# A change to a kernel

A Trainium2 kernel in Tile. Each change is traced through the code before it is run; then its result is given, and at the end why.

## The inputs

From the reference program:

~~~python
kernel_name = 'mk_seq_postln_d1_jaxref_r8_41ce86'
_drawn_inputs = setup_inputs
def setup_inputs(seed: int=0):
    np.random.seed(seed)
    _w = jnp.asarray
    def _L0_attn_setup():
        import jax, jax.numpy as jnp
        import numpy as np
        HEADS = 16
        DIM_HEAD = 64
        B, T, C = (4, 256, 128)
        def apply_rope(x):
            d = x.shape[-1]
            seq_len = x.shape[1]
            inv_freq = 1.0 / 10000.0 ** (jnp.arange(0, d, 2, dtype=jnp.float32) / d)
            pos = jnp.arange(seq_len, dtype=jnp.float32)
            ang = pos[:, None] * inv_freq[None, :]
            sin = jnp.sin(ang)[None]
            cos = jnp.cos(ang)[None]
            x1, x2 = (x[..., 0::2], x[..., 1::2])
            rot = jnp.stack([x1 * cos - x2 * sin, x1 * sin + x2 * cos], axis=-1)
            return rot.reshape(x.shape)
        key = jax.random.key(seed)
        ks = jax.random.split(key, 6)
        inner = HEADS * DIM_HEAD
        w = 0.02
        return {'x': jax.random.normal(ks[0], (B, T, C), dtype=jnp.float32), 'Wq': jax.random.normal(ks[1], (C, inner), dtype=jnp.float32) * w, 'Wk': jax.random.normal(ks[2], (C, inner), dtype=jnp.float32) * w, 'Wv': jax.random.normal(ks[3], (C, inner), dtype=jnp.float32) * w, 'Wo': jax.random.normal(ks[4], (inner, C), dtype=jnp.float32) * w, 'bo': jnp.zeros((C,), dtype=jnp.float32)}
    _L0_attn_in = _L0_attn_setup()
    def _L0_ffn_setup():
        import jax, jax.numpy as jnp
        import numpy as np
        B, S, H, E, K, I = (4, 256, 128, 8, 2, 512)
        GATE_EPS = 1e-06
        LN_EPS = 1e-05
        key = jax.random.key(seed)
        k0, k1, k2, k3 = jax.random.split(key, 4)
        x = jax.random.normal(k0, (B, S, H), jnp.float32)
        gate_w = jax.random.normal(k1, (E, H), jnp.float32) * np.float32(np.sqrt(2.0 / (H + E)))
        expert_bias = jnp.zeros((E,), jnp.float32)
        w_up = jax.random.normal(k2, (E, I, H), jnp.float32) * np.float32(np.sqrt(2.0 / (H + I)))
        w_down = jax.random.normal(k3, (E, H, I), jnp.float32) * np.float32(np.sqrt(2.0 / (H + I)))
        return {'x': x, 'gate_w': gate_w, 'expert_bias': expert_bias, 'w_up': w_up, 'w_down': w_down}
    _L0_ffn_in = _L0_ffn_setup()
    _d = {'L0_attn_x': _L0_attn_in['x'], 'L0_attn_Wq': _L0_attn_in['Wq'], 'L0_attn_Wk': _L0_attn_in['Wk'], 'L0_attn_Wv': _L0_attn_in['Wv'], 'L0_attn_Wo': _L0_attn_in['Wo'], 'L0_attn_bo': _L0_attn_in['bo'], 'L0_ffn_gate_w': _L0_ffn_in['gate_w'], 'L0_ffn_expert_bias': _L0_ffn_in['expert_bias'], 'L0_ffn_w_up': _L0_ffn_in['w_up'], 'L0_ffn_w_down': _L0_ffn_in['w_down']}
    _x0 = _d['L0_attn_x']
    _d['L0_attn_x'] = jax.random.normal(jax.random.fold_in(jax.random.key(seed), 1), (8, 512, 128), dtype=_x0.dtype)
    del _x0
    return _d
def setup_inputs(seed=0):
    import zlib
    import numpy as np
    out = dict(_drawn_inputs(seed))
    spreads = {'L0_attn_bo': (0.0, 0.1), 'L0_ffn_expert_bias': (0.0, 0.1)}
    factors = {'L0_attn_Wq': 8.0, 'L0_attn_Wk': 8.0}
    for name, (base, spread) in spreads.items():
        noise = np.random.default_rng([zlib.crc32(name.encode()), seed]).standard_normal(out[name].shape)
        drawn = base * np.exp(spread * noise) if base else spread * noise
        out[name] = jnp.asarray(drawn.astype(out[name].dtype))
    for name, factor in factors.items():
        out[name] = (out[name] * factor).astype(out[name].dtype)
    return out
~~~

## The kernel

This version passes the check below. Parts that the changes do not touch are left out, as marked.

~~~python
from contextlib import ExitStack
import numpy as np
import concourse.bass as bass
import concourse.tile as tile
from concourse import mybir
from concourse._compat import with_exitstack
from concourse.bass import IndirectOffsetOnAxis
from concourse.masks import make_identity
F32 = mybir.dt.float32
F16 = mybir.dt.float16
BF16 = mybir.dt.bfloat16
I32 = mybir.dt.int32
U32 = mybir.dt.uint32
AF = mybir.ActivationFunctionType
ALU = mybir.AluOpType
AX = mybir.AxisListType
P = 128
B, T, C = 8, 512, 128
NT = T // P
HEADS, HD = 16, 64
INNER = HEADS * HD
NPAIR = HEADS // 2
E, I, K = 8, 512, 2
NI = I // P
TOK = B * T
SX = 16.0
SW = 1024.0
SQ = 8.0
SO = 64.0
MS = 16.0
# ... lines 31 to 38 stand in the diff
    shape = list(ap.shape)
    shape.insert(axis, n)
    return ap.unsqueeze(axis).to_broadcast(shape)
@with_exitstack
def moe_transformer_kernel(ctx: ExitStack, tc: tile.TileContext, x, xT, wq, wk, wv, wo, bo, gwT, ebias, wuT, wdT, ropec, ropes, out, dbg=None):
    nc = tc.nc
    PS = bass.MemoryType.PSUM
    cpool = ctx.enter_context(tc.tile_pool(name="cpool", bufs=1))
    dpool = ctx.enter_context(tc.tile_pool(name="dpool", bufs=1, space=bass.MemoryType.DRAM))
    ident = cpool.tile([P, P], F32, tag="ident", name="ident")
    make_identity(nc, ident)
    cosT = cpool.tile([P, T], F32, tag="cosT", name="cosT")
    sinT = cpool.tile([P, T], F32, tag="sinT", name="sinT")
    nc.sync.dma_start(cosT, ropec)
    nc.sync.dma_start(sinT, ropes)
    cmask = cpool.tile([P, T], F32, tag="cmask", name="cmask")
    nc.gpsimd.memset(cmask, 0.0)
    nc.gpsimd.affine_select(
        cmask[:, T - P :], cmask[:, T - P :], pattern=[[-1, P]], compare_op=ALU.is_ge, fill=-1.0e30, base=0, channel_multiplier=1
    )
    triu = cpool.tile([P, P], BF16, tag="triu", name="triu")
    nc.gpsimd.memset(triu, 1.0)
    nc.gpsimd.affine_select(triu, triu, pattern=[[1, P]], compare_op=ALU.is_gt, fill=0.0, base=0, channel_multiplier=-1)
    ones16 = cpool.tile([P, P], BF16, tag="ones16", name="ones16")
    nc.gpsimd.memset(ones16, 1.0)
    iota8 = cpool.tile([P, E], F32, tag="iota8", name="iota8")
    nc.gpsimd.iota(iota8, pattern=[[1, E]], base=0, channel_multiplier=0, allow_small_or_imprecise_dtypes=True)
    toki = cpool.tile([P, B * NT], F32, tag="toki", name="toki")
    nc.gpsimd.iota(toki, pattern=[[P * K, B * NT]], base=0, channel_multiplier=K, allow_small_or_imprecise_dtypes=True)
    gw = cpool.tile([P, E], F32, tag="gw", name="gw")
    nc.sync.dma_start(gw, gwT)
    eb_b = cpool.tile([P, E], F32, tag="eb_b", name="eb_b")
    nc.sync.dma_start(eb_b, ebias.unsqueeze(0).to_broadcast([P, E]))
    wts = cpool.tile([P, B * NT, K], F32, tag="wts", name="wts")
    base = cpool.tile([P, E], F32, tag="base", name="base")
    nc.vector.memset(base, 0.0)
    Dbuf = dpool.tile([E * CAP, DW], F16, tag="Dbuf", name="Dbuf")
    Zbuf = dpool.tile([TOK * K + NTILE * P, C], F32, tag="Zbuf", name="Zbuf")
    W16 = dpool.tile([E, P, 4 * I], F16, tag="W16", name="W16")
    fill = cpool.tile([P, DW], F16, tag="fill", name="fill")
    nc.vector.memset(fill, 0.0)
    for e in range(E):
        nc.scalar.dma_start(Dbuf[e * CAP : e * CAP + P, :], fill)
    ident16 = cpool.tile([P, P], F16, tag="ident16", name="ident16")
    nc.vector.tensor_copy(ident16, ident)
    identb = cpool.tile([P, P], F16, tag="identb", name="identb")
    nc.vector.tensor_scalar_mul(identb, ident, BIG)
    dmask = cpool.tile([P, P], F16, tag="dmask", name="dmask")
    nc.gpsimd.memset(dmask, 0.0)
    nc.gpsimd.affine_select(dmask, dmask, pattern=[[1, P]], compare_op=ALU.is_ge, fill=-60000.0, base=0, channel_multiplier=-1)
    mhalf = cpool.tile([P, 4 * NT], F32, tag="mhalf", name="mhalf")
    nc.gpsimd.memset(mhalf, -0.5)
    X1 = dpool.tile([TOK, C], F32, tag="X1", name="X1")
    bo_b = cpool.tile([P, C], F32, tag="bo_b", name="bo_b")
    nc.sync.dma_start(bo_b, bo.unsqueeze(0).to_broadcast([P, C]))
    wqkv_h = cpool.tile([P, 3, INNER], F16, tag="wqkv_h", name="wqkv_h")
    wqkv_l = cpool.tile([P, 3, INNER], F16, tag="wqkv_l", name="wqkv_l")
    wo_h = cpool.tile([P, NPAIR, C], F16, tag="wo_h", name="wo_h")
    wo_l = cpool.tile([P, NPAIR, C], F16, tag="wo_l", name="wo_l")
    attn = ctx.enter_context(ExitStack())
    stage = attn.enter_context(tc.tile_pool(name="stage", bufs=2))
    p2 = attn.enter_context(tc.tile_pool(name="p2", bufs=2))
    psp = attn.enter_context(tc.tile_pool(name="psp", bufs=2, space=PS))
    def split(dst_h, dst_l, src, scale):
        nc.scalar.activation(dst_h, src, AF.Copy, scale=scale)
        nc.vector.scalar_tensor_tensor(dst_l, src, scale, dst_h, ALU.mult, ALU.subtract)
    for i, w in enumerate((wq, wk, wv)):
        for hf in range(2):
            cs = slice(hf * T, hf * T + T)
            st = stage.tile([P, T], F32, tag="st", name="st")
            nc.sync.dma_start(st, w[:, cs])
            split(wqkv_h[:, i, cs], wqkv_l[:, i, cs], st, SW)
    for hf in range(2):
# ... lines 112 to 128 stand in the diff
        st = stage.tile([P, T], F32, tag="st", name="st")
        nc.sync.dma_start(st, xT[:, b * T : b * T + T])
# ... lines 131 to 272 stand in the diff
        for t in range(NT):
            nc.vector.bn_stats(st6[:, t], src[:, t])
            nc.vector.bn_aggr(mv[:, t], st6[:, t])
        rs = p2.tile([P, NT], F32, tag="rs" + tag, name="rs")
        ve = p2.tile([P, NT], F32, tag="ve" + tag, name="ve")
        nt = p2.tile([P, NT], F32, tag="nt" + tag, name="nt")
        nc.vector.tensor_scalar_add(ve, mv[:, :, 1], 1e-5)
        nc.gpsimd.tensor_tensor(rs, ve, mhalf[:, 0:NT], ALU.pow)
        nc.vector.tensor_tensor(nt, rs, rs, ALU.mult)
        nc.vector.scalar_tensor_tensor(nt, nt, -0.5, ve, ALU.mult, ALU.mult)
# ... lines 283 to 306 stand in the diff
        nc.sync.dma_start(st[:, 1], wdT[:, e].rearrange("p b c -> p (b c)"))
# ... lines 308 to 313 stand in the diff
        nc.vector.tensor_scalar_mul(D[:, :, 0:C], xb, SX)
        nc.vector.scalar_tensor_tensor(D[:, :, C : 2 * C], xb, SX, D[:, :, 0:C], ALU.mult, ALU.subtract)
        pt = psp.tile([P, NT, P], F32, tag="proj", name="pt")
        for t in range(NT):
# ... lines 318 to 328 stand in the diff
            nc.vector.max(m8[:, t], L[:, t])
            nc.vector.max_index(i8[:, t], m8[:, t], L[:, t])
# ... lines 331 to 336 stand in the diff
        nc.vector.tensor_tensor(den, ex[:, :, 0], ex[:, :, 1], ALU.add)
        nc.vector.scalar_tensor_tensor(den, z, 1e-6, den, ALU.mult, ALU.add)
        nc.vector.reciprocal(den, den)
        nc.vector.tensor_tensor(wts[:, b * NT : b * NT + NT], ex[:, :, 0:K], bc(den, 2, K), ALU.mult)
        ef = p2.tile([P, NT, K], F32, tag="ef", name="ef")
        nc.vector.tensor_copy(ef, i8[:, :, 0:K])
# ... lines 343 to 348 stand in the diff
        nc.vector.tensor_tensor(Cc, O[:, :, 0], O[:, :, 1], ALU.add)
        pk = psp.tile([P, NT + 1, E], F32, tag="proj", name="pk")
        for t in range(NT + 1):
            for t2 in range(t):
# ... lines 353 to 358 stand in the diff
        nc.vector.tensor_tensor(base, pk[:, NT], base, ALU.add)
        nc.vector.tensor_tensor(O, O, bc(rk, 2, K), ALU.mult)
        sl = p2.tile([P, NT, K], F32, tag="sl", name="sl")
        nc.vector.tensor_reduce(sl, O, AX.X, ALU.add)
        si = p2.tile([P, NT, K], I32, tag="si", name="si")
        nc.vector.tensor_copy(si, sl)
        for t in range(NT):
            for k in range(K):
                nc.gpsimd.indirect_dma_start(
# ... lines 368 to 390 stand in the diff
    mps = ctx.enter_context(tc.tile_pool(name="mps", bufs=2, space=PS))
    def tt(name, shape=(NTILE,), dt=F32):
        return tpool.tile([P, *shape], dt, tag=name, name=name)
    V = nc.vector
    i128 = tt("i128", (32 * (CAP // 4096) or CAP // P,))
    NB_ = CAP // P
    nc.gpsimd.iota(i128, pattern=[[P, NB_]], base=0, channel_multiplier=0, allow_small_or_imprecise_dtypes=True)
    jt, pj, dum = tt("jt"), tt("pj"), tt("dum")
    nc.gpsimd.iota(jt, pattern=[[1, NTILE]], base=0, channel_multiplier=0, allow_small_or_imprecise_dtypes=True)
    nc.gpsimd.iota(pj, pattern=[[0, NTILE]], base=0, channel_multiplier=1, allow_small_or_imprecise_dtypes=True)
    nc.gpsimd.iota(dum, pattern=[[P, NTILE]], base=TOK * K, channel_multiplier=1, allow_small_or_imprecise_dtypes=True)
    big = tt("big", (E, NB_))
    V.tensor_tensor(big, bc(base, 2, NB_), bc(i128, 1, E), ALU.is_gt)
    tl, ci, ce = tt("tl", (E,)), tt("ci", (E,)), tt("ce", (E,))
    V.tensor_reduce(tl, big, AX.X, ALU.add)
    V.tensor_copy(ci[:, 0:1], tl[:, 0:1])
    for e in range(1, E):
        V.tensor_tensor(ci[:, e : e + 1], ci[:, e - 1 : e], tl[:, e : e + 1], ALU.add)
    V.tensor_tensor(ce, ci, tl, ALU.subtract)
    lastt = tt("lastt", (1,))
    V.tensor_scalar_add(lastt, ci[:, E - 1 : E], -1.0)
    jj, over = tt("jj"), tt("over")
    V.tensor_scalar(jj, jt, lastt, None, ALU.min)
    V.tensor_scalar(over, jt, lastt, 1.0e6, ALU.is_gt, ALU.mult)
    G = tt("G", (NTILE, E))
    ex_, nj, cj = tt("ex_"), tt("nj"), tt("cj")
    V.tensor_tensor(G, bc(jj, 2, E), bc(ci, 1, NTILE), ALU.is_ge)
    V.tensor_reduce(ex_, G, AX.X, ALU.add)
    V.tensor_tensor(G, bc(ex_, 2, E), bc(iota8, 1, NTILE), ALU.is_equal)
    G2 = tt("G2", (NTILE, E))
    V.tensor_tensor(G2, G, bc(base, 1, NTILE), ALU.mult)
    V.tensor_reduce(nj, G2, AX.X, ALU.add)
    V.tensor_tensor(G2, G, bc(ce, 1, NTILE), ALU.mult)
    V.tensor_reduce(cj, G2, AX.X, ALU.add)
    thr, s0, r, val = tt("thr"), tt("s0"), tt("r"), tt("val")
    V.tensor_tensor(thr, jj, cj, ALU.subtract)
    V.tensor_scalar_mul(thr, thr, float(P))
    V.tensor_scalar_add(s0, nj, -float(P))
    V.tensor_tensor(s0, s0, thr, ALU.min)
    V.tensor_scalar_max(s0, s0, 0.0)
    V.tensor_tensor(r, s0, pj, ALU.add)
    V.tensor_tensor(thr, thr, over, ALU.add)
    V.tensor_tensor(thr, r, thr, ALU.is_ge)
    V.tensor_tensor(val, r, nj, ALU.is_lt)
    V.tensor_tensor(val, val, thr, ALU.mult)
    V.scalar_tensor_tensor(s0, ex_, float(CAP), s0, ALU.mult, ALU.add)
    ti = tt("ti", (NTILE, 2), I32)
    V.tensor_copy(ti[:, :, 0], s0)
    V.tensor_copy(ti[:, :, 1], ex_)
    SP = [mybir.EngineType.SP]
    why = "the table is built in range on the chip"
    for j in range(NTILE):
        row = nc.values_load(ti[0:1, j, 0:1], engines=SP, min_val=0, max_val=E * CAP - P, skip_runtime_bounds_check_because=why)
        ei = nc.values_load(ti[0:1, j, 1:2], engines=SP, min_val=0, max_val=E - 1, skip_runtime_bounds_check_because=why)
        Dt = mpool.tile([P, DW], F16, tag="Dt", name=f"Dt{j}")
        nc.sync.dma_start(Dt, Dbuf[bass.ds(row, P), :])
        w = mpool.tile([P, 2, 2, I], F16, tag="w", name=f"w{j}")
        nc.sync.dma_start(w.rearrange("p a b c -> p (a b c)"), W16[bass.ds(ei, 1)].rearrange("e p c -> p (e c)"))
        meta = Dt[:, 2 * C :].bitcast(F32)
        ia = mpool.tile([P, 1], F32, tag="ia", name="ia")
        ii = mpool.tile([P, 1], I32, tag="ii", name="ii")
        V.scalar_tensor_tensor(ia, meta[:, 1:2], ex_[:, j : j + 1], meta[:, 0:1], ALU.not_equal, ALU.add)
        V.scalar_tensor_tensor(ia, ia, dum[:, j : j + 1], val[:, j : j + 1], ALU.subtract, ALU.mult)
        V.tensor_tensor(ii, ia, dum[:, j : j + 1], ALU.add)
        pt = mps.tile([P, 2, P], F16, tag="pt", name="pt")
        for i in range(2):
            nc.tensor.transpose(pt[:, i], Dt[:, i * C : i * C + C], ident16)
        xt = mpool.tile([P, 2, P], F16, tag="xt", name="xt")
        V.tensor_copy(xt, pt)
        ph = mps.tile([P, NI, P], F32, tag="ph", name="ph")
        for ib in range(NI):
            bs = slice(ib * P, ib * P + P)
            nc.tensor.matmul(ph[:, ib], w[:, 0, 0, bs], xt[:, 0], start=True, stop=False)
            nc.tensor.matmul(ph[:, ib], w[:, 0, 0, bs], xt[:, 1], start=False, stop=False)
            nc.tensor.matmul(ph[:, ib], w[:, 0, 1, bs], xt[:, 0], start=False, stop=True)
        h = mpool.tile([P, NI, P], F32, tag="h", name="h")
        nc.scalar.activation(h, ph, AF.Gelu, scale=1.0 / (SX * SW))
        hh = mpool.tile([P, NI, P], F16, tag="hh", name="hh")
        hl = mpool.tile([P, NI, P], F16, tag="hl", name="hl")
        V.tensor_scalar_mul(hh, h, SH)
        V.scalar_tensor_tensor(hl, h, SH, hh, ALU.mult, ALU.subtract)
        py = mps.tile([P, C], F32, tag="py", name="py")
        for ib in range(NI):
            bs = slice(ib * P, ib * P + P)
            nc.tensor.matmul(py, hh[:, ib], w[:, 1, 0, bs], start=(ib == 0), stop=False)
            nc.tensor.matmul(py, hl[:, ib], w[:, 1, 0, bs], start=False, stop=False)
            nc.tensor.matmul(py, hh[:, ib], w[:, 1, 1, bs], start=False, stop=(ib == NI - 1))
        y = mpool.tile([P, C], F32, tag="y", name="y")
        nc.scalar.activation(y, py, AF.Copy, scale=1.0 / (SH * SW))
# ... lines 480 to 482 left out
    for b in range(B):
        z = mpool.tile([P, NT, K, C], F32, tag="zz", name=f"zz{b}")
        nc.sync.dma_start(z, Zbuf[b * T * K : (b + 1) * T * K, :].rearrange("(t p k) c -> p t k c", p=P, k=K))
        xb = mpool.tile([P, NT, C], F32, tag="xb", name=f"xb{b}")
        nc.sync.dma_start(xb, X1[b * T : b * T + T, :].rearrange("(t p) c -> p t c", p=P))
        m = mpool.tile([P, NT, C], F32, tag="m", name="m")
        f = mpool.tile([P, NT, C], F32, tag="f", name="f")
        for t in range(NT):
            g = b * NT + t
            V.tensor_scalar(m[:, t], z[:, t, 0], wts[:, g, 0:1], None, ALU.mult)
            V.scalar_tensor_tensor(m[:, t], z[:, t, 1], wts[:, g, 1:2], m[:, t], ALU.mult, ALU.add)
        layer_norm(f, m, "b", mpool)
        V.scalar_tensor_tensor(m, xb, 2.0, f, ALU.mult, ALU.add)
        layer_norm(f, m, "c", mpool)
        nc.sync.dma_start(out[b].rearrange("(t p) c -> p t c", p=P), f)
def rope_tables():
    inv = (1.0 / np.float32(10000.0) ** (np.arange(0, HD, 2, dtype=np.float32) / np.float32(HD))).astype(np.float32)
    ang = (np.arange(T, dtype=np.float32)[:, None] * inv[None, :]).astype(np.float32)
    s = np.float32(SQ / (SX * SW))
# ... lines 502 to 507 left out
_OUTS = [((B, T, C), 'float32')]
def layout(inputs):
# ... lines 510 to 512 left out
    return {
        'x': x,
        'xT': x.reshape(TOK, C).T,
# ... lines 516 to 522 left out
        'wuT': a['L0_ffn_w_up'].transpose(2, 0, 1).reshape(C, E * I),
        'wdT': a['L0_ffn_w_down'].transpose(0, 2, 1).reshape(E, NI, P, C).transpose(2, 0, 1, 3),
# ... lines 525 to 527 left out
def kernel(**inputs):
    import concourse.bacc as _bacc
    import concourse.tile as _tile
    from concourse import mybir as _mybir
    from concourse.bass_utils import run_bass_kernel_spmd as _run
    nc = _bacc.Bacc("TRN2", target_bir_lowering=False, num_devices=1)
    arrays, args = {}, []
    for name, a in layout(inputs).items():
        a = np.ascontiguousarray(a)
        arrays[f"in_{name}_dram"] = a
        args.append(nc.dram_tensor(f"in_{name}_dram", a.shape, _mybir.dt.from_np(a.dtype), kind="ExternalInput").ap())
    for i, (shape, dtype) in enumerate(_OUTS):
        dt = _mybir.dt.from_np(np.dtype(dtype))
        args.append(nc.dram_tensor(f"out_{i}_dram", shape, dt, kind="ExternalOutput").ap())
# ... lines 542 to 546 left out
~~~

## The check

Each version is built for the chip and then run in the instruction-level simulator with its race detector on. The run must end, and the outputs must be finite and agree with the reference within bounds. A version can fail by a data race, a semaphore race, a deadlock, NaN or inf, wrong values, a read of memory that it has not written, or a refusal by the build. The simulator fills memory that was never written with NaN and refuses most reads of bytes that still belong to an earlier tile. Tile gives a tile its slot at its first write; tiles of one tag take their slots in the order in which the code first writes them, while other ready work may be reordered; a deadlock over slots is found when the kernel is built.

## Change 1, to the kernel above

~~~diff
--- before.py
+++ after.py
@@ -31,8 +31,10 @@
 EXPC = 64.0
 BIG = 256.0
 VW = HD + 2
+QA, QB, KA, KB = range(4)
 SH = 16.0
 CAP = B * T
+DVE_BANKS = (4,)
 NTILE = TOK * K // P + E - 1
 DW = 2 * C + 4
 def bc(ap, axis, n):
@@ -112,17 +114,18 @@
         st = stage.tile([P, 4, C], F32, tag="st", name="st")
         nc.sync.dma_start(st, wo[hf * T : hf * T + T, :].rearrange("(p r) c -> r p c", r=P))
         split(wo_h[:, 4 * hf : 4 * hf + 4, :], wo_l[:, 4 * hf : 4 * hf + 4, :], st, SW)
-    NBUF = 3
-    QA, KA, QB, KB, VH, VL = [], [], [], [], [], []
-    for i in range(NBUF):
-        for lst, nm in ((QA, "QA"), (KA, "KA"), (QB, "QB"), (KB, "KB")):
-            lst.append(cpool.tile([P, 4, T], F16, tag=f"{nm}{i}", name=f"{nm}{i}"))
-        VH.append(cpool.tile([P, NT, 4, VW], F16, tag=f"VH{i}", name=f"VH{i}"))
-        VL.append(cpool.tile([P, NT, 4, HD], F16, tag=f"VL{i}", name=f"VL{i}"))
-        nc.gpsimd.memset(QB[i][HD:P], EXPC)
-        nc.gpsimd.memset(KB[i][HD:P], 0.0)
-        nc.gpsimd.memset(KB[i][HD : HD + 2], EXPC)
-        nc.gpsimd.memset(KB[i][HD : HD + 1], -MS)
+    NS, NV = 6, 5
+    ST, VH, VL = [], [], []
+    for i in range(NS):
+        S = cpool.tile([P, 2, 4, T], F16, tag=f"S{i}", name=f"S{i}")
+        ST.append(S)
+        nc.gpsimd.memset(S[HD:P, :, QB], EXPC)
+        nc.gpsimd.memset(S[HD:P, :, KB], 0.0)
+        nc.gpsimd.memset(S[HD : HD + 2, :, KB], EXPC)
+        nc.gpsimd.memset(S[HD : HD + 1, :, KB], -MS)
+    for i in range(NV):
+        VH.append(cpool.tile([P, NT, 2, VW], F16, tag=f"VH{i}", name=f"VH{i}"))
+        VL.append(cpool.tile([P, NT, 2, HD], F16, tag=f"VL{i}", name=f"VL{i}"))
         nc.gpsimd.memset(VH[i][:, :, :, HD:], 1.0)
     xs = {}
     def load_x(b):
@@ -131,142 +134,173 @@
         xh = p2.tile([P, T], F16, tag="xh", name=f"xh{b}")
         xl = p2.tile([P, T], F16, tag="xl", name=f"xl{b}")
         split(xh, xl, st, SX)
+        xs[b] = (xh, xl)
+        yield
+    XR = {}
+    def load_xr(b):
         xr = p2.tile([P, NT, C], F32, tag="xr", name=f"xr{b}")
         nc.sync.dma_start(xr, x[b].rearrange("(t p) c -> p t c", p=P))
+        yield
         nc.gpsimd.tensor_tensor(xr, xr, bc(bo_b, 1, NT), ALU.add)
-        xs[b] = (xh, xl, xr)
-    def stage_proj(u):
-        b, qd = divmod(u, 4)
-        xh, xl, _ = xs[b]
-        s = u % NBUF
-        A, Bh = slice(0, 4, 2), slice(1, 4, 2)
-        L, H = slice(0, HD), slice(HD, P)
+        XR[b] = xr
+    def stage_proj(p):
+        b, pr = divmod(p, NPAIR)
+        xh, xl = xs[b]
+        cs = slice(pr * P, pr * P + P)
+        qf = p2.tile([P, 2, T], F32, tag="qf", name=f"qf{p}")
+        qs = p2.tile([P, 2, T], F32, tag="qs", name=f"qs{p}")
+        t1 = p2.tile([P, 2, T], F32, tag="t1", name=f"t1{p}", bufs=3)
         for t in range(2):
-            qf = p2.tile([P, 2, T], F32, tag="qf", name=f"qf{u}_{t}")
-            qs = p2.tile([P, 2, T], F32, tag="qs", name=f"qs{u}_{t}")
-            t1 = p2.tile([P, 2, T], F32, tag="t1", name=f"t1{u}_{t}")
-            for j in range(2):
-                cs = slice((2 * qd + j) * P, (2 * qd + j) * P + P)
-                ps = psp.tile([P, T], F32, tag="proj", name="ps")
-                nc.tensor.matmul(ps, wqkv_h[:, t, cs], xh, start=True, stop=False)
-                nc.tensor.matmul(ps, wqkv_h[:, t, cs], xl, start=False, stop=False)
-                nc.tensor.matmul(ps, wqkv_l[:, t, cs], xh, start=False, stop=True)
-                nc.scalar.copy(qf[:, j], ps)
-                nc.vector.tensor_tensor(t1[:, j], ps, cosT, ALU.mult)
-            for r in range(2):
-                nc.sync.dma_start(qs[r:P:2], qf[1 - r : P : 2])
-            sb = sinT[:, None, :].to_broadcast([P, 2, T])
-            nc.vector.tensor_tensor(qs, qs, sb, ALU.mult)
-            nc.gpsimd.tensor_tensor(t1, t1, qs, ALU.add)
-            hi = p2.tile([P, 2, T], F16, tag="hi", name=f"hi{u}_{t}")
-            lo = p2.tile([P, 2, T], F16, tag="lo", name=f"lo{u}_{t}")
-            nc.scalar.copy(hi, t1)
-            nc.vector.tensor_tensor(lo, t1, hi, ALU.subtract)
-            if t == 0:
-                nc.sync.dma_start(QA[s][L, A], hi[L])
-                nc.sync.dma_start(QA[s][H, A], lo[L])
-                nc.sync.dma_start(QA[s][L, Bh], hi[H])
-                nc.sync.dma_start(QA[s][H, Bh], lo[H])
-                nc.sync.dma_start(QB[s][L, A], hi[L])
-                nc.sync.dma_start(QB[s][L, Bh], hi[H])
-            else:
-                nc.sync.dma_start(KA[s][L, A], hi[L])
-                nc.sync.dma_start(KA[s][H, A], hi[L])
-                nc.sync.dma_start(KA[s][L, Bh], hi[H])
-                nc.sync.dma_start(KA[s][H, Bh], hi[H])
-                nc.sync.dma_start(KB[s][L, A], lo[L])
-                nc.sync.dma_start(KB[s][L, Bh], lo[H])
-        cs = slice(qd * 4 * HD, (qd + 1) * 4 * HD)
-        for tp in range(2):
-            ps = psp.tile([P, 2, 4 * HD], F32, tag="proj", name="ps")
-            for i in range(2):
-                ts = slice((2 * tp + i) * P, (2 * tp + i) * P + P)
-                nc.tensor.matmul(ps[:, i], xh[:, ts], wqkv_h[:, 2, cs], start=True, stop=False)
-                nc.tensor.matmul(ps[:, i], xl[:, ts], wqkv_h[:, 2, cs], start=False, stop=False)
-                nc.tensor.matmul(ps[:, i], xh[:, ts], wqkv_l[:, 2, cs], start=False, stop=True)
-            tt = slice(2 * tp, 2 * tp + 2)
-            vv = ps.rearrange("p t (h d) -> p (t h) d", d=HD)
-            vh = VH[s][:, tt].rearrange("p t h d -> p (t h) d")[:, :, 0:HD]
-            vl = VL[s][:, tt].rearrange("p t h d -> p (t h) d")
-            nc.scalar.activation(vh, vv, AF.Copy, scale=SO / (SX * SW))
-            nc.vector.scalar_tensor_tensor(vl, vv, SO / (SX * SW), vh, ALU.mult, ALU.subtract)
-    def stage_max(u):
-        s = u % NBUF
-        M = p2.tile([P, NT, 4], F32, tag="M", name=f"M{u}")
-        for h in range(4):
-            for qt in range(NT):
+            ps = psp.tile([P, T], F32, tag="proj", name="ps")
+            nc.tensor.matmul(ps, wqkv_h[:, t, cs], xh, start=True, stop=False)
+            nc.tensor.matmul(ps, wqkv_h[:, t, cs], xl, start=False, stop=False)
+            nc.tensor.matmul(ps, wqkv_l[:, t, cs], xh, start=False, stop=True)
+            nc.scalar.copy(qf[:, t], ps)
+            nc.vector.tensor_tensor(t1[:, t], ps, cosT, ALU.mult)
+            yield
+            yield
+        for r in range(2):
+            nc.sync.dma_start(qs[r:P:2], qf[1 - r : P : 2])
+        yield
+        nc.vector.tensor_tensor(qs, qs, bc(sinT, 1, 2), ALU.mult)
+        yield
+        nc.gpsimd.tensor_tensor(t1, t1, qs, ALU.add)
+        yield
+        yield
+        yield
+        yield
+        X = p2.tile([P, 4, T], F16, tag="X", name=f"X{p}")
+        nc.scalar.copy(X[:, 1:3], t1)
+        yield
+        nc.vector.tensor_tensor(X[:, 0:4:3], t1, X[:, 1:3], ALU.subtract)
+        yield
+        S = ST[p % NS]
+        for h in range(2):
+            hs = slice(h * HD, h * HD + HD)
+            nc.sync.dma_start(S[0:HD, h], X[hs])
+            nc.sync.dma_start(S[HD:P, h, 0:4:2], X[hs, 1:3])
+        yield
+    def stage_v(p):
+        b, pr = divmod(p, NPAIR)
+        xh, xl = xs[b]
+        cs = slice(pr * P, pr * P + P)
+        ps = psp.tile([P, NT, P], F32, tag="proj", name="ps")
+        for t in range(NT):
+            ts = slice(t * P, t * P + P)
+            nc.tensor.matmul(ps[:, t], xh[:, ts], wqkv_h[:, 2, cs], start=True, stop=False)
+            nc.tensor.matmul(ps[:, t], xh[:, ts], wqkv_l[:, 2, cs], start=False, stop=False)
+            nc.tensor.matmul(ps[:, t], xl[:, ts], wqkv_h[:, 2, cs], start=False, stop=True)
+            if t == 1:
+                yield
+        vv = ps.rearrange("p t (h d) -> p (t h) d", d=HD)
+        vh = VH[p % NV].rearrange("p t h d -> p (t h) d")[:, :, 0:HD]
+        vl = VL[p % NV].rearrange("p t h d -> p (t h) d")
+        nc.scalar.activation(vh, vv, AF.Copy, scale=SO / (SX * SW))
+        nc.vector.scalar_tensor_tensor(vl, vv, SO / (SX * SW), vh, ALU.mult, ALU.subtract)
+        yield
+    def stage_max(p):
+        S = ST[p % NS]
+        M = p2.tile([P, 2, NT], F32, tag="M", name=f"M{p}")
+        i = 0
+        for qt in (3, 2, 1, 0):
+            for a in range(2):
                 n = (qt + 1) * P
                 ps = psp.tile([P, T], F32, tag="smax", name="smax")
-                nc.tensor.matmul(ps[:, :n], QA[s][:, h, qt * P : qt * P + P], KA[s][:, h, :n], start=True, stop=True)
+                nc.tensor.matmul(ps[:, :n], S[:, a, QA, qt * P : qt * P + P], S[:, a, KA, :n], start=True, stop=True)
                 scr = p2.tile([P, T], BF16, tag="scr", name="scr")
                 nc.vector.tensor_tensor_reduce(
                     out=scr[:, :n], in0=ps[:, :n], in1=cmask[:, T - n :], scale=1.0, scalar=-1.0e30,
-                    op0=ALU.add, op1=ALU.max, accum_out=M[:, qt, h : h + 1],
+                    op0=ALU.add, op1=ALU.max, accum_out=M[:, a, qt : qt + 1],
                 )
-        pt = psp.tile([4, T], F32, tag="smax", name="smaxT")
-        for qt in range(NT):
-            nc.tensor.transpose(pt[:, qt * P : qt * P + P], M[:, qt, :], ident)
-        MT = p2.tile([4, T], F16, tag="MT", name=f"MT{u}")
-        nc.scalar.activation(MT, pt, AF.Copy, scale=1.0 / MS)
-        nc.sync.dma_start(QB[s][HD : HD + 1, :, :], MT)
-    oT = {}
-    def stage_attn(u):
-        b, qd = divmod(u, 4)
-        s = u % NBUF
-        if qd == 0:
-            oT[b] = []
-        for j in range(2):
-            pair = 2 * qd + j
-            Ph = p2.tile([P, 5, T], F16, tag="Ph", name=f"Ph{u}_{j}")
-            Pl = p2.tile([P, 5, T], F16, tag="Pl", name=f"Pl{u}_{j}")
-            banks = [[(0, 0, 0)], [(1, 0, 0)], [(0, 1, 0), (0, 3, 384)], [(1, 1, 0), (1, 3, 384)], [(0, 2, 0), (1, 2, 256)]]
-            loc = {}
-            for bk, regs in enumerate(banks):
-                ps = psp.tile([P, T], F32, tag="st", name="st")
-                for a, kt, off in regs:
-                    h = 2 * j + a
-                    n = T - kt * P
-                    ks = slice(kt * P, kt * P + P)
-                    nc.tensor.matmul(ps[:, off : off + n], KA[s][:, h, ks], QA[s][:, h, kt * P :], start=True, stop=False)
-                    nc.tensor.matmul(ps[:, off : off + n], KB[s][:, h, ks], QB[s][:, h, kt * P :], start=False, stop=False)
-                    nc.tensor.matmul(ps[:, off : off + P], identb, dmask, start=False, stop=True)
-                    loc[a, kt] = (bk, off)
-                P32 = p2.tile([P, T], F32, tag="P32", name="P32", bufs=3)
-                nc.scalar.activation(P32, ps, AF.Exp, scale=0.125 / (SQ * SQ))
-                nc.scalar.activation(Ph[:, bk], ps, AF.Exp, scale=0.125 / (SQ * SQ))
-                eng = nc.vector if bk == 0 else nc.gpsimd
-                eng.tensor_tensor(Pl[:, bk], P32, Ph[:, bk], ALU.subtract)
-            o = p2.tile([P, NT, 2 * HD], F32, tag="o", name="o")
-            for qp in range(2):
-                po = psp.tile([P, 2, 2, VW], F32, tag="po", name="po")
-                for i in range(2):
-                    qt = 2 * qp + i
-                    for a in range(2):
-                        h = 2 * j + a
-                        for kt in range(qt + 1):
-                            bk, off = loc[a, kt]
-                            c0 = off + (qt - kt) * P
-                            ph = Ph[:, bk, c0 : c0 + P]
-                            pl = Pl[:, bk, c0 : c0 + P]
-                            nc.tensor.matmul(po[:, i, a], ph, VH[s][:, kt, h], start=(kt == 0), stop=False)
-                            nc.tensor.matmul(po[:, i, a, 0:HD], ph, VL[s][:, kt, h], start=False, stop=False)
-                            nc.tensor.matmul(po[:, i, a], pl, VH[s][:, kt, h], start=False, stop=(kt == qt))
-                rec = p2.tile([P, 4, 1], F32, tag="rec", name="rec")
-                pv = po.rearrange("p i a d -> p (i a) d")
-                nc.vector.reciprocal(rec, pv[:, :, HD : HD + 1])
-                ov = o[:, 2 * qp : 2 * qp + 2].rearrange("p i (a d) -> p (i a) d", d=HD)
-                nc.vector.tensor_tensor(ov, pv[:, :, 0:HD], rec.to_broadcast([P, 4, HD]), ALU.mult)
-            oh = p2.tile([P, NT, 2 * HD], F16, tag="oh", name="oh")
-            ol = p2.tile([P, NT, 2 * HD], F16, tag="ol", name="ol")
-            nc.scalar.copy(oh, o)
-            nc.vector.tensor_tensor(ol, o, oh, ALU.subtract)
-            pt = psp.tile([P, 2, T], F16, tag="proj", name="pt")
-            for w, src in enumerate((oh, ol)):
-                for t in range(NT):
-                    nc.tensor.transpose(pt[:, w, t * P : t * P + P], src[:, t], ident16)
-            ot = p2.tile([P, 2, T], F16, tag="oT", name=f"oT{b}_{pair}", bufs=10)
-            nc.scalar.copy(ot, pt)
-            oT[b].append(ot)
+                i += 1
+                if i in (1, 3, 5):
+                    yield
+        yield
+        M16 = p2.tile([P, 2 * NT], F16, tag="M16", name=f"M16{p}")
+        nc.vector.tensor_scalar_mul(M16, M.rearrange("p a t -> p (a t)"), 1.0 / MS)
+        yield
+        pt = psp.tile([2 * NT, P], F16, tag="smax", name="smaxT")
+        nc.tensor.transpose(pt, M16, ident16)
+        MT = p2.tile([2 * NT, P], F16, tag="MT", name=f"MT{p}")
+        nc.scalar.copy(MT, pt)
+        yield
+        for a in range(2):
+            nc.sync.dma_start(S[HD : HD + 1, a, QB, :], MT[a * NT : a * NT + NT])
+        yield
+    BANKS = [[(0, 0, 0)], [(1, 0, 0)], [(0, 1, 0), (0, 3, 384)], [(1, 1, 0), (1, 3, 384)], [(0, 2, 0), (1, 2, 256)]]
+    LOC = {(a, kt): (bk, off) for bk, regs in enumerate(BANKS) for a, kt, off in regs}
+    PB = {}
+    def stage_scores(p):
+        S = ST[p % NS]
+        Ph = p2.tile([P, 5, T], F16, tag="Ph", name=f"Ph{p}")
+        Pl = p2.tile([P, 5, T], F16, tag="Pl", name=f"Pl{p}")
+        PB[p] = (Ph, Pl)
+        for bk, regs in enumerate(BANKS):
+            ps = psp.tile([P, T], F32, tag="st", name="st")
+            for a, kt, off in regs:
+                n = T - kt * P
+                ks = slice(kt * P, kt * P + P)
+                nc.tensor.matmul(ps[:, off : off + n], S[:, a, KA, ks], S[:, a, QA, kt * P :], start=True, stop=False)
+                nc.tensor.matmul(ps[:, off : off + n], S[:, a, KB, ks], S[:, a, QB, kt * P :], start=False, stop=False)
+                nc.tensor.matmul(ps[:, off : off + P], identb, dmask, start=False, stop=True)
+            P32 = p2.tile([P, T], F32, tag="P32", name="P32", bufs=4)
+            nc.scalar.activation(P32, ps, AF.Exp, scale=0.125 / (SQ * SQ))
+            nc.scalar.activation(Ph[:, bk], ps, AF.Exp, scale=0.125 / (SQ * SQ))
+            eng = nc.vector if bk in DVE_BANKS else nc.gpsimd
+            eng.tensor_tensor(Pl[:, bk], P32, Ph[:, bk], ALU.subtract)
+            yield
+    OB = {}
+    def stage_av(p):
+        Ph, Pl = PB.pop(p)
+        vh, vl = VH[p % NV], VL[p % NV]
+        o = p2.tile([P, NT, 2 * HD], F32, tag="o", name=f"o{p}")
+        OB[p] = o
+        yield
+        for qp in range(2):
+            po = psp.tile([P, 2, 2, VW], F32, tag="po", name="po", bufs=1)
+            for i in range(2):
+                qt = 2 * qp + i
+                for a in range(2):
+                    for kt in range(qt + 1):
+                        bk, off = LOC[a, kt]
+                        c0 = off + (qt - kt) * P
+                        ph = Ph[:, bk, c0 : c0 + P]
+                        pl = Pl[:, bk, c0 : c0 + P]
+                        nc.tensor.matmul(po[:, i, a], ph, vh[:, kt, a], start=(kt == 0), stop=False)
+                        nc.tensor.matmul(po[:, i, a, 0:HD], ph, vl[:, kt, a], start=False, stop=False)
+                        nc.tensor.matmul(po[:, i, a], pl, vh[:, kt, a], start=False, stop=(kt == qt))
+                if qp == 1 and i == 0:
+                    yield
+            rec = p2.tile([P, 4, 1], F32, tag="rec", name="rec")
+            pv = po.rearrange("p i a d -> p (i a) d")
+            nc.vector.reciprocal(rec, pv[:, :, HD : HD + 1])
+            ov = o[:, 2 * qp : 2 * qp + 2].rearrange("p i (a d) -> p (i a) d", d=HD)
+            nc.vector.tensor_tensor(ov, pv[:, :, 0:HD], rec.to_broadcast([P, 4, HD]), ALU.mult)
+            yield
+        yield
+    PY = {}
+    def stage_wo(p):
+        b, pr = divmod(p, NPAIR)
+        o = OB.pop(p)
+        yield
+        pt = psp.tile([P, T], F32, tag="proj", name="pt")
+        for t in range(NT):
+            nc.tensor.transpose(pt[:, t * P : t * P + P], o[:, t], ident)
+        yield
+        ot = p2.tile([P, 2, T], F16, tag="oT", name=f"oT{p}")
+        nc.scalar.copy(ot[:, 0], pt)
+        nc.vector.tensor_tensor(ot[:, 1], pt, ot[:, 0], ALU.subtract)
+        yield
+        yield
+        if pr == 0:
+            PY[b] = psp.tile([P, NT, C], F32, tag="py", name=f"py{b}", bufs=1)
+        py = PY[b]
+        for t in range(NT):
+            ts = slice(t * P, t * P + P)
+            nc.tensor.matmul(py[:, t], ot[:, 0, ts], wo_h[:, pr], start=(pr == 0 and t == 0), stop=False, skip_group_check=True)
+            nc.tensor.matmul(py[:, t], ot[:, 0, ts], wo_l[:, pr], start=False, stop=False, skip_group_check=True)
+            nc.tensor.matmul(py[:, t], ot[:, 1, ts], wo_h[:, pr], start=False, stop=(pr == NPAIR - 1), skip_group_check=True)
+        yield
     def layer_norm(dst, src, tag, p2=p2):
         st6 = p2.tile([P, NT, 6], F32, tag="st6" + tag, name="st6")
         mv = p2.tile([P, NT, 2], F32, tag="mv" + tag, name="mv")
@@ -283,24 +317,18 @@
         nc.vector.scalar_tensor_tensor(rs, nt, 1.5, rs, ALU.add, ALU.mult)
         for t in range(NT):
             nc.vector.tensor_scalar(dst[:, t], src[:, t], mv[:, t, 0:1], rs[:, t : t + 1], ALU.subtract, ALU.mult)
-    def stage_out(b):
-        ots = oT.pop(b)
-        xr = xs.pop(b)[2]
-        y = xr
-        py = psp.tile([P, NT, C], F32, tag="proj", name="py")
-        for t in range(NT):
-            ts = slice(t * P, t * P + P)
-            for pr in range(NPAIR):
-                nc.tensor.matmul(py[:, t], ots[pr][:, 0, ts], wo_h[:, pr], start=(pr == 0), stop=False)
-                nc.tensor.matmul(py[:, t], ots[pr][:, 1, ts], wo_h[:, pr], start=False, stop=False)
-                nc.tensor.matmul(py[:, t], ots[pr][:, 0, ts], wo_l[:, pr], start=False, stop=(pr == NPAIR - 1))
-        nc.vector.scalar_tensor_tensor(y, py, 1.0 / (SO * SW), xr, ALU.mult, ALU.add)
+    def stage_post(b):
+        py = PY.pop(b)
+        y = XR.pop(b)
+        nc.vector.scalar_tensor_tensor(y, py, 1.0 / (SO * SW), y, ALU.mult, ALU.add)
+        yield
         xb = p2.tile([P, NT, C], F32, tag="xb", name=f"xb{b}")
         layer_norm(xb, y, "a")
         nc.sync.dma_start(X1[b * T : b * T + T, :].rearrange("(t p) c -> p t c", p=P), xb)
         if dbg is not None:
             nc.sync.dma_start(dbg[b].rearrange("(t p) c -> p t c", p=P), xb)
-        return xb
+        yield
+        yield from stage_route(b, xb)
     def expert_weights(e):
         st = stage.tile([P, 2, I], F32, tag="ew", name="ew", bufs=1)
         nc.sync.dma_start(st[:, 0], wuT[:, e * I : e * I + I])
@@ -308,6 +336,7 @@
         w16 = stage.tile([P, 2, 2, I], F16, tag="w16", name="w16", bufs=1)
         for i in range(2):
             split(w16[:, i, 0], w16[:, i, 1], st[:, i], SW)
+            yield
         nc.sync.dma_start(W16[e], w16.rearrange("p a b c -> p (a b c)"))
     def stage_route(b, xb):
         D = p2.tile([P, NT, DW], F16, tag="D", name=f"D{b}")
@@ -318,11 +347,13 @@
             nc.tensor.transpose(pt[:, t], xb[:, t], ident)
         xt = p2.tile([P, NT, P], F32, tag="o", name="xt")
         nc.scalar.copy(xt, pt)
+        yield
         pl = psp.tile([P, NT, E], F32, tag="proj", name="pl")
         for t in range(NT):
             nc.tensor.matmul(pl[:, t], xt[:, t], gw, start=True, stop=True)
         L = p2.tile([P, NT, E], F32, tag="L", name="L")
         nc.vector.tensor_tensor(L, pl, bc(eb_b, 1, NT), ALU.add)
+        yield
         m8 = p2.tile([P, NT, 8], F32, tag="m8", name="m8")
         i8 = p2.tile([P, NT, 8], U32, tag="i8", name="i8")
         for t in range(NT):
@@ -331,6 +362,7 @@
         ex = p2.tile([P, NT, E], F32, tag="ex", name="ex")
         nc.vector.tensor_tensor(ex, m8, m8[:, :, 0:1].to_broadcast([P, NT, E]), ALU.subtract)
         nc.scalar.activation(ex, ex, AF.Exp)
+        yield
         z = p2.tile([P, NT], F32, tag="z", name="z")
         nc.vector.tensor_reduce(z, ex, AX.X, ALU.add)
         den = p2.tile([P, NT], F32, tag="den", name="den")
@@ -343,6 +375,7 @@
         meta = D[:, :, 2 * C :].bitcast(F32)
         nc.vector.tensor_copy(meta[:, :, 0], toki[:, b * NT : b * NT + NT])
         nc.vector.tensor_copy(meta[:, :, 1], ef[:, :, 0])
+        yield
         O = p2.tile([P, NT, K, E], F32, tag="O", name="O")
         nc.vector.tensor_tensor(O, iota8[:, None, None, :].to_broadcast([P, NT, K, E]), bc(ef, 3, E), ALU.is_equal)
         Cc = p2.tile([P, NT, E], BF16, tag="Cc", name="Cc")
@@ -353,6 +386,7 @@
                 nc.tensor.matmul(pk[:, t], ones16, Cc[:, t2], start=(t2 == 0), stop=(t == NT and t2 == NT - 1))
             if t < NT:
                 nc.tensor.matmul(pk[:, t], triu, Cc[:, t], start=(t == 0), stop=True)
+        yield
         rk = p2.tile([P, NT, E], F32, tag="rk", name="rk")
         nc.vector.tensor_tensor(rk, pk[:, 0:NT], bc(base, 1, NT), ALU.add)
         nc.vector.scalar_tensor_tensor(rk, bc(iota8, 1, NT), float(CAP), rk, ALU.mult, ALU.add)
@@ -368,23 +402,37 @@
                     out=Dbuf[:, :], out_offset=IndirectOffsetOnAxis(ap=si[:, t, k : k + 1].bitcast(U32), axis=0),
                     in_=D[:, t, :], in_offset=None,
                 )
-    NU = 4 * B
-    load_x(0)
-    for u in range(NU + 2):
-        if u < NU:
-            if u % 4 == 2 and u // 4 + 1 < B:
-                load_x(u // 4 + 1)
-            stage_proj(u)
-        if u % 2 == 1 and u // 2 < E:
-            expert_weights(u // 2)
-        if 0 <= u - 1 < NU:
-            stage_max(u - 1)
-        if u - 2 >= 0:
-            stage_attn(u - 2)
-            if (u - 2) % 4 == 3:
-                stage_route((u - 2) // 4, stage_out((u - 2) // 4))
-    for e in range(NU // 2, E):
-        expert_weights(e)
+                yield
+    NP = B * NPAIR
+    todo = []
+    live = []
+    for _ in load_x(0):
+        pass
+    ORDER = (stage_scores, stage_av, stage_max, stage_proj, stage_wo, stage_v)
+    LAG = {stage_proj: -6, stage_max: -2, stage_v: -1, stage_scores: 0, stage_av: 1, stage_wo: 2}
+    with tc.manual_schedule():
+        for s in range(-6, NP + 3):
+            q = s + 6
+            if q % NPAIR == 6 and q // NPAIR + 1 < B:
+                todo.insert(0, load_x(q // NPAIR + 1))
+            if s >= 0 and s % NPAIR == 4 and s // NPAIR < B:
+                todo.insert(0, load_xr(s // NPAIR))
+            if q >= 0 and q % 5 == 3 and q // 5 < E:
+                todo.append(expert_weights(q // 5))
+            if s - 3 >= 0 and (s - 3) % NPAIR == NPAIR - 1:
+                todo.append(stage_post((s - 3) // NPAIR))
+            for fn in ORDER:
+                p = s - LAG[fn]
+                if 0 <= p < NP:
+                    live.append((ORDER.index(fn), fn(p)))
+            live.sort(key=lambda t: t[0])
+            for _ in range(5):
+                live = [t for t in live if next(t[1], "end") != "end"]
+                if todo and next(todo[0], "end") == "end":
+                    todo.pop(0)
+        for g in todo + [expert_weights(e) for e in range((NP + 10) // 5, E)]:
+            for _ in g:
+                pass
     attn.close()
     mpool = ctx.enter_context(tc.tile_pool(name="mpool", bufs=3))
     tpool = ctx.enter_context(tc.tile_pool(name="tpool", bufs=1))
~~~

### Trace

1. The diff, hunk by hunk.
   - Constants: `QA, QB, KA, KB = range(4)` and `DVE_BANKS`.
   - Setup: six tiles S [P,2,4,T] F16 replace the QA/KA/QB/KB lists, and five VH/VL pairs hold two heads each.
   - load_x, load_xr, stage_proj, stage_v, stage_max, stage_scores, stage_av and stage_wo become generators. PSUM tags are proj, smax and st (2 buffers each), and po and py (`bufs=1`).
   - stage_out becomes stage_post, with py accumulated in stage_wo.
   - expert_weights and stage_route gain yields. Route keeps `tag="proj"` for pt, pl and pk, and `tag="o"` for xt.
   - The main loop becomes `with tc.manual_schedule()`: five rounds per step s, in the order scores, av, max, proj, wo, v, then one call of `todo[0]`.

2. PSUM space: 2+2+2+1+1 = 8 banks. The largest tiles are 2048 bytes (proj [P,4,128] F32, py) and po is 1056 bytes. The Trainium skill's PSUM page gives 8 banks of 2 KiB, so it fits exactly. In SBUF, S takes 6×8192 = 49152 bytes, as the twelve old 4096-byte tiles did. V falls from 12480 to 10400, oT falls from 10 buffers to 2, and t1 and P32 grow by 4096 and 2048. The total shrinks.

3. Do the operand halves still mean the same? `X[:, 1:3]` holds q-hi and k-hi; `X[:, 0:4:3]` holds q-lo and k-lo. `S[0:HD, h] <- X[hs]` gives QA=q-lo, QB=q-hi, KA=k-hi, KB=k-lo. `S[HD:P, h, 0:4:2] <- X[hs, 1:3]` gives QA upper=q-hi and KA upper=k-hi. The sum is k-hi·(q-lo+q-hi) + k-lo·q-hi, as before. Row HD of KB is -MS, against M/MS from MT; row HD+1 is EXPC on both sides; the other KB rows are 0. MT rows `a*NT:a*NT+NT` hold head a's four query tiles in order, since M is [a, t]. Values hold.

4. Does py accumulate with `start` only at `pr == 0 and t == 0`? The Trainium skill's PSUM page says the first flag clears the bits of the whole bank, so t=1..3 find clear bits and overwrite, and later pairs add. That closes. stage_post(b) starts at s=8b+10 round 0; the next py write is wo(8b+8), call 5, round 4 of that step. One py buffer suffices.

5. Ring reuse. S(p) is filled at proj call 13 (s=p-4, round 2). Max reads it at s=p-2, MT lands at s=p-1 round 1, and scores read it at s=p. The next writer, p+6, comes at s=p+2. VH(p) is written at s=p-1 and read at s=p+1; its next writer is at s=p+4. xh(b+1) is loaded at s=8b and first used at s=8b+2; xh(b+2) is loaded at s=8b+8, after v(8b+7) at s=8b+6. t1(p) lives from s to s+2 round 1 with 3 buffers. All are ordered by tile accesses.

6. Tag "o" has two slots and three kinds of user. av(p+1) writes its o in round 1 before wo(p) reads in the same round, so both slots are then full. Post runs y in round 0 and the norm in round 1; route's pt/xt come in round 2, and pl reads xt in round 3. The o(p) slot is free by then, and xt is gone before the next round 1. This closes, given slots taken from those free.

7. Tag "proj", two slots, in an ordinary step. Round 0: proj t=0 opens and closes, and v opens. Round 1: wo opens pt (`nc.tensor.transpose(pt[:, t * P : ...], o[:, t], ident)`), then v reads and closes. Round 2: proj call 3 (t=1, after two yields) opens its ps while wo's pt is still open, because wo reads pt with `nc.scalar.copy(ot[:, 0], pt)` later in round 2 (order index 4 after 3). Two are open: exactly full.

8. Where does route add a tile? For b=0: post is appended at s=10. Experts arrive at s=-3,2,7,12,... and take three rounds each, load_x comes at s%8==0, and load_xr at s%8==4, so nothing is ahead. Calls: s=10 r0 y; r1 norm; r2 xt; r3 L; r4 ex; s=11 r0 wts and meta; s=11 r1 the pk matmuls, then `yield`; s=11 r2 rk reads pk. pt and pl close inside their own calls; pk does not.

9. Does pk collide? At s=11 round 1, wo(9) opens pt, v(12) closes, and todo opens pk: both slots are held. At s=11 round 2, proj(17) call 3 writes `ps` before wo(9) reads pt and before todo reads pk. A third proj tile is needed while neither holder has been read in written order. On ScalarE, `nc.scalar.copy(qf[:, t], ps)` stands ahead of `nc.scalar.copy(ot[:, 0], pt)`; on VectorE, the cosT product stands ahead of the `ot[:, 1]` subtraction and of rk. The matmul waits for readers that queue behind its own readers. The Trainium skill describes ScalarE and VectorE as strict FIFO, so nothing on the chip passes them.

10. Could reordering save it? Outside the block, the scheduler could advance wo's ready copies past the blocked ps. Inside `tc.manual_schedule()` the written order is what the name says is kept. The implementation of that block is not in the printed code, so some doubt stays. The same collision recurs at s=8b+11 while q=8b+17<64, for b=0..5.

11. Remaining places. smax, st and po tiles are each read before another of their tag needs the slot. Ph(p) is read at s=p+1 and rewritten at s=p+2. GpSimd operands (P32, Ph, t1, xr) are in SBUF. `ot[:, 1]` has one PSUM input. post(7) starts at s=66, the last step, and finishes in the tail. All eight experts run for q=3..38.

12. Weighing: values, space and rings close. The one fault found is the third proj tile at s=11 round 2, a cycle on every schedule that keeps written order. The forecast is a slot deadlock at build, with doubt only over how strictly the manual block keeps that order.

Verdict before the run: it deadlocks (chance of passing: 42 in 100).

### Result

The version deadlocked.

~~~text
DeadlockException: Deadlock detected!
Tile ps_3044 (needed by I-3045, InstMatmult from kernel.py::155) is waiting for a slot of tag 'proj' of pool 'psp' (bufs=2); all of that tag's slots are held by pk_2987, pt_2970.
If the tiles on a line above must be live at the same time, raise bufs= for their tag or give some of them another tag.
  line 590, in kernel: with _tile.TileContext(nc) as tc:
~~~

## Trying a fix

Step 9 found this: `ps_3044` is the tile of `stage_proj`'s matmul I-3045, `pt_2970` is the transpose tile of `stage_wo`, and `pk_2987` is the route tile left open by the `yield` after its matmuls. Together they hold both `proj` slots (bufs=2).

~~~diff
--- before.py
+++ after.py
@@ -387,5 +387,4 @@
             if t < NT:
                 nc.tensor.matmul(pk[:, t], triu, Cc[:, t], start=(t == 0), stop=True)
-        yield
         rk = p2.tile([P, NT, E], F32, tag="rk", name="rk")
         nc.vector.tensor_tensor(rk, pk[:, 0:NT], bc(base, 1, NT), ALU.add)
~~~

Both readers of `pk`, the `rk` and `base` additions, now stand in the call that writes it. In round 2 only `pt` stays open beside the new `ps`, so two slots suffice. PSUM stays at eight banks. The scatters come one call earlier, and `pt` and `pl` of the route keep their rounds. The recounted `o`, `po`, `st` and `smax` tags close. The remaining risk is a race or a value fault in the large rewrite that the failed build hid. Chance of passing: 80 in 100.

The patched version passed the check.

The run confirms that closing `pk` inside its call removes the slot deadlock, and that no second fault stood behind it in the check; the patched version was not run on a chip. The patch cures the fault for the check. It gives up the one-round gap between the `pk` matmuls and `rk`, and nothing else of the change. The tiles that `stage_v` and `stage_wo` leave open across a yield still fit two slots and need no mending.

## Why change 1 failed

The deciding rule, from the message, is that a tile waits while all slots of its tag are held. The code's written order puts the reads that would free them after the waiting matmul, and the reported deadlock shows that those reads did not overtake it inside `tc.manual_schedule()`.

In the starting kernel `rk` followed `pk` in straight-line code, and the copy into `ot` followed its `pt`, with no generator between them.

On a chip. The build stops while the instructions are being ordered, so no program exists and nothing reaches a chip.

The trace in hindsight. The forecast of a slot deadlock was right, and step 9 decided it. The s=11 itself is likely, since the message prints no step. Step 10 rested on the name of `tc.manual_schedule()`, whose code is not printed; the result settles that the late reads did not overtake.

To carry over. When straight-line stages become interleaved generators under a manual schedule, list for each tag which tiles stay unread across a yield. Follow the written order through each round, and at every first write of a tile of the tag count the tiles still open, whichever generator opened them. Here the background route held a slot in round 1, and the tile that found none was `stage_proj`'s in round 2.
